# A change to a kernel

A Trainium2 kernel in Tile for eight cores. Each change is traced through the code before it is run; then its result is given, and at the end why.

## The inputs

From the reference program:

~~~python
kernel_name = 'mk_recurrent_d1_jaxref_r4_8e75fa'
~~~

The reference program's inputs, by name, type and shape, before any split over the cores:

~~~text
L0_attn_x: bfloat16 [8, 1024, 256]
L0_attn_Wq: bfloat16 [256, 256]
L0_attn_Wk: bfloat16 [256, 256]
L0_attn_Wv: bfloat16 [256, 256]
L0_attn_Wo: bfloat16 [256, 256]
L0_attn_rel_emb: bfloat16 [32, 16]
L0_ffn_router_weight: bfloat16 [8, 256]
L0_ffn_gate_up_proj: bfloat16 [8, 512, 256]
L0_ffn_down_proj: bfloat16 [8, 256, 256]
~~~

## The kernel

This version passes the check below.

~~~python
from contextlib import ExitStack
import numpy as np
import ml_dtypes
from math import log
import concourse.bass as bass
from concourse import mybir
F32 = mybir.dt.float32
BF = mybir.dt.bfloat16
I32 = mybir.dt.int32
U32 = mybir.dt.uint32
ACT = mybir.ActivationFunctionType
ALU = mybir.AluOpType
AX = mybir.AxisListType
BFN = ml_dtypes.bfloat16
S, D, H, HD, E, F = 1024, 256, 16, 16, 8, 256
NT = S // 128
NSL = 23
RW = 258
MESH = ("core_a", "core_b", "hbm")
GROUP = [list(range(8))]
def input_shard_spec():
    return {
        "L0_attn_x": (MESH, None, None),
        "L0_ffn_gate_up_proj": (MESH, None, None),
        "L0_ffn_down_proj": (MESH, None, None),
    }
def _rope_table():
    inv = 1.0 / 10000.0 ** (np.arange(0, HD, 2, dtype=np.float32) / HD)
    fr = np.outer(np.arange(S, dtype=np.float32), inv)
    emb = np.concatenate([fr, fr], -1)
    blk = np.concatenate([np.cos(emb).T, np.sin(emb).T], 0)
    return np.tile(blk, (4, 1)).astype(np.float32)
def _buckets():
    rp = np.arange(256)
    large = 16 + (np.log(np.maximum(rp.astype(np.float32), 1.0) / np.float32(16)) / np.float32(log(8)) * np.float32(16)).astype(np.int32)
    return np.where(rp < 16, rp, np.minimum(large, 31))
def _bias_onehot():
    b = _buckets()
    o = np.zeros((33, 384), np.float32)
    for j in range(383):
        d = j - 127
        if d < 0:
            o[32, j] = 1.0
        else:
            o[b[d], j] += 1.0
            o[31, j] -= 1.0
    return o
def _dupsum():
    r = np.arange(128)
    return ((r[:, None] // 32 == r[None] // 32) & (r[:, None] % 16 == r[None] % 16)).astype(np.float32)
def _bf_consts():
    i = np.eye(128, dtype=np.float32)
    u = np.triu(np.ones((128, 128), np.float32), 1)
    return np.concatenate([i, i[::-1], _dupsum(), u, np.ones((128, 128), np.float32)], 1).astype(BFN)
def _row_ids():
    t = np.arange(NT)[None, :, None] * 128 + np.arange(128)[:, None, None]
    return (t + 1024 * np.arange(2)[None, None, :]).astype(np.int32)
def _small_consts():
    e = np.arange(8, dtype=np.float32)
    t = np.arange(24, dtype=np.float32)
    return np.tile(np.concatenate([e, t])[None], (128, 1)).astype(np.float32)
def kernel(tc, ins, outs):
    nc = tc.nc
    x = ins["L0_attn_x"]
    out = outs[0]
    c_bf = nc.inline_tensor(_bf_consts(), name="c_bf")
    c_rope = nc.inline_tensor(_rope_table(), name="c_rope")
    c_oh = nc.inline_tensor(_bias_onehot().astype(BFN), name="c_bias_onehot")
    c_rid = nc.inline_tensor(_row_ids().reshape(128, 16), name="c_rid")
    c_sm = nc.inline_tensor(_small_consts(), name="c_small")
    eb_dram = nc.dram_tensor("eb_scratch", [16, 384], BF)
    xg_d = nc.dram_tensor("xg_scratch", [NSL * 128, RW], BF)
    y_d = nc.dram_tensor("y_scratch", [2 * S, D], BF)
    PE, AC, DV, PO, SP = (mybir.EngineType.PE, mybir.EngineType.Activation, mybir.EngineType.DVE, mybir.EngineType.Pool, mybir.EngineType.SP)
    with (
        tc.sbuf_pool(name="const", bufs=1) as cp,
        tc.sbuf_pool(name="keep", bufs=1) as kp,
        tc.sbuf_pool(name="tmp", bufs=2) as tp,
        tc.psum_pool(name="psS", bufs=2) as pS,
        tc.psum_pool(name="psA", bufs=1) as pA,
        tc.psum_pool(name="psM", bufs=3) as pM,
    ):
        def misc(dt=F32):
            t = pM.tile([128, 512], F32, tag="m")
            return t if dt == F32 else t[:].bitcast(BF)
        xb = kp.tile([128, NT, D], BF, name="xb")
        xr = x[0].rearrange("(t p) d -> p t d", p=128)
        cbf = cp.tile([128, 640], BF, name="cbf")
        ident, flip, dup, utri, ones = (cbf[:, i * 128:(i + 1) * 128] for i in range(5))
        wraw = {}
        for nm in ("Wq", "Wk", "Wv", "Wo"):
            wraw[nm] = cp.tile([128, 2, D], BF, name="w_" + nm)
        def loadw(eng, nm):
            eng.dma_start(out=wraw[nm][:], in_=ins["L0_attn_" + nm][:, :].rearrange("(b p) n -> p b n", p=128))
        gu = cp.tile([128, 4, D], BF, name="gu")
        dn = cp.tile([128, 2, F], BF, name="dn")
        rw = cp.tile([E, D], BF, name="rw")
        rope = [cp.tile([128, 512], F32, name="rope%d" % n) for n in range(2)]
        oh = cp.tile([33, 384], BF, name="oh")
        rel = cp.tile([33, H], BF, name="rel")
        sm = cp.tile([128, 32], F32, name="sm")
        rid = cp.tile([128, 16], I32, name="rid")
        fill = cp.tile([128, RW], BF, name="fill")
        xn = kp.tile([128, NT, 2, RW], BF, name="xn")
        KZ = [[kp.tile([128, 4, 512], BF, name="KZ%d%d" % (g, n)) for n in range(2)] for g in range(4)]
        xnT = [kp.tile([128, 2, 512], BF, name="xnT%d" % n) for n in range(2)]
        xnR = [kp.tile([128, 2, 512], BF, name="xnR%d" % n) for n in range(2)]
        QT = [[kp.tile([128, 512], BF, name="QT%d%d" % (g, n)) for n in range(2)] for g in range(4)]
        VA = [kp.tile([128, H, 17], BF, name="VA%d" % t) for t in range(NT)]
        EB = [kp.tile([128, 4, 256], BF, name="EB%d" % g) for g in range(4)]
        wall = kp.tile([128, 8, 1536], BF, name="wall", tag="big")
        wmine = kp.tile([128, 1536], BF, name="wmine")
        G = [kp.tile([128, D], F32, name="G%d" % t) for t in range(NT)]
        ctx = [kp.tile([128, 2, D], BF, name="ctx%d" % i) for i in range(4)]
        ymine = kp.tile([128, NT, D], BF, name="ymine")
        yy = kp.tile([128, 2, NT, D], BF, name="yy")
        mh = kp.tile([128, NT], F32, name="mh")
        nc.vector.memset(rel[:], -30000.0)
        nc.gpsimd.memset(mh[:], -0.5)
        nc.gpsimd.memset(fill[:], 2.0)
        nc.sync.dma_start(out=xb[:, 0:4, :], in_=xr[:, 0:4, :])
        nc.scalar.dma_start(out=cbf[:], in_=c_bf[:, :])
        loadw(nc.sync, "Wq")
        loadw(nc.scalar, "Wk")
        nc.sync.dma_start(out=rel[0:32, :], in_=ins["L0_attn_rel_emb"][:, :])
        nc.scalar.dma_start(out=oh[:], in_=c_oh[:, :])
        nc.scalar.dma_start(out=xb[:, 4:8, :], in_=xr[:, 4:8, :])
        nc.sync.dma_start(out=rope[0][:], in_=c_rope[:, 0:512])
        loadw(nc.scalar, "Wv")
        nc.sync.dma_start(out=rw[:], in_=ins["L0_ffn_router_weight"][:, :])
        nc.sync.dma_start(out=gu[:], in_=ins["L0_ffn_gate_up_proj"][0].rearrange("(b p) d -> p b d", p=128))
        nc.sync.dma_start(out=dn[:], in_=ins["L0_ffn_down_proj"][0].rearrange("(b p) d -> p b d", p=128))
        nc.sync.dma_start(out=sm[:], in_=c_sm[:, :])
        nc.sync.dma_start(out=rid[:], in_=c_rid[:, :])
        nc.sync.dma_start(out=xg_d[:, :].rearrange("(s p) d -> p s d", p=128), in_=fill[:].unsqueeze(1).to_broadcast([128, NSL, RW]))
        nc.vector.memset(KZ[0][0][:], 0.0)
        nc.vector.memset(KZ[1][0][:], 0.0)
        nc.gpsimd.memset(KZ[2][0][:].bitcast(F32), 0.0)
        nc.gpsimd.memset(KZ[3][0][:].bitcast(F32), 0.0)
        pb = misc()
        nc.tensor.matmul(pb[0:16, 0:384], lhsT=rel[:], rhs=oh[:], start=True, stop=True)
        eb0 = tp.tile([16, 384], BF, name="eb0", bufs=1)
        nc.scalar.activation(eb0[:], pb[0:16, 0:384], ACT.Exp)
        nc.scalar.dma_start(out=eb_dram[:, :], in_=eb0[:])
        def padded(nm):
            wp = cp.tile([128, 2, H, 4, 8], BF, name="p_" + nm)
            wv = wraw[nm][:].rearrange("p b (h u e) -> p b h u e", h=H, u=2)
            for b in range(2):
                nc.gpsimd.tensor_copy(wp[:, b, :, 0:2, :], wv[:, b])
                nc.gpsimd.tensor_scalar(wp[:, b, :, 2, :], wv[:, b, :, 1, :], -1.0, 0.0, ALU.mult, ALU.add)
                nc.gpsimd.tensor_copy(wp[:, b, :, 3, :], wv[:, b, :, 0, :])
            return wp[:].rearrange("p b h u e -> p b (h u e)")
        lnt = {}
        def ln_stats(hf):
            st = tp.tile([128, 4, 6], F32, name="st%d" % hf, bufs=1)
            mv = tp.tile([128, 4, 2], F32, name="mv%d" % hf, bufs=1)
            ve = tp.tile([128, 4], F32, name="ve%d" % hf, bufs=1)
            rstd = tp.tile([128, 4], F32, name="rstd%d" % hf, bufs=1)
            for i in range(4):
                nc.vector.bn_stats(st[:, i, :], xb[:, 4 * hf + i, :])
            for i in range(4):
                nc.vector.bn_aggr(mv[:, i, :], st[:, i, :])
            nc.vector.tensor_scalar(ve[:], mv[:, :, 1], 1e-5, None, ALU.add)
            nc.gpsimd.tensor_tensor(rstd[:], ve[:], mh[:, 0:4], ALU.pow)
            lnt[hf] = (mv, rstd)
        def ln_apply(hf):
            mv, rstd = lnt[hf]
            for i in range(4):
                t = 4 * hf + i
                nc.vector.tensor_scalar(xn[:, t, 0, 0:256], xb[:, t, :], mv[:, i, 0:1], rstd[:, i:i + 1], ALU.subtract, ALU.mult)
            for db in range(2):
                px = misc(BF)
                for i in range(4):
                    nc.tensor.transpose(px[:, i * 128:(i + 1) * 128], xn[:, 4 * hf + i, 0, db * 128:(db + 1) * 128], ident)
                nc.vector.tensor_copy(xnT[hf][:, db, :], px[:, 0:512])
            for db in range(2):
                nc.gpsimd.tensor_copy(xnR[hf][:, db, :].rearrange("p (t q) -> p t q", t=4), rev(xnT[hf][:, db, :]))
        def rev(ap):
            return bass.AP(ap.tensor, ap.offset + 127, [list(ap.ap[0]), [128, 4], [-1, 128]])
        def qk(g, n):
            pk = misc()
            for b in range(2):
                nc.tensor.matmul(pk[:], lhsT=wkp[:, b, g * 128:(g + 1) * 128], rhs=rev(xnT[n][:, b, :]), start=b == 0, stop=b == 1)
            ka = tp.tile([128, 512], BF, name="ka")
            nc.vector.tensor_tensor(ka[:].rearrange("p (t q) -> p t q", t=4), pk[:].rearrange("p (t q) -> p t q", t=4), rev(rope[n][:]), ALU.mult)
            pq = misc()
            for b in range(2):
                nc.tensor.matmul(pq[:], lhsT=wqp[:, b, g * 128:(g + 1) * 128], rhs=xnT[n][:, b, :], start=b == 0, stop=b == 1)
            nc.vector.scalar_tensor_tensor(QT[g][n][:], pq[:], 0.25, rope[n][:], ALU.mult, ALU.mult)
            yield
            pd = misc()
            nc.tensor.matmul(pd[:], lhsT=dup, rhs=ka[:], start=True, stop=True)
            if (g, n) == (0, 0):
                for j in range(4):
                    (nc.scalar.copy if j < 2 else nc.vector.tensor_copy)(KZ[g][n][32 * j:32 * j + 32, j, :], pd[32 * j:32 * j + 32, :])
            else:
                kd = tp.tile([128, 512], BF, name="kd")
                (nc.scalar.copy if n == 0 else nc.vector.tensor_copy)(kd[:], pd[:])
                for j in range(4):
                    nc.sync.dma_start(out=KZ[g][n][32 * j:32 * j + 32, j, :], in_=kd[32 * j:32 * j + 32, :])
            yield
        def vproj(t):
            pv = misc()
            for b in range(2):
                nc.tensor.matmul(pv[:, 0:256], lhsT=xnR[t // 4][:, b, (t % 4) * 128:(t % 4) * 128 + 128], rhs=wraw["Wv"][:, b, :], start=b == 0, stop=b == 1)
            (nc.scalar.copy if t < 4 else nc.vector.tensor_copy)(VA[t][:, :, 0:16], pv[:, 0:256].rearrange("p (h e) -> p h e", h=H))
        S_, A_ = {}, {}
        units = [(qb, g, kt) for g in range(4) for qb in (0, 1) for kt in range(2 * qb + 2)]
        units += [(qb, g, kt) for qb in (2, 3) for g in range(4) for kt in range(2 * qb + 2)]
        def geo(u):
            qb, g, kt = u
            q0 = max(kt * 128, qb * 256)
            return q0, qb * 256 + 256 - q0, q0 - kt * 128
        def scores(i):
            qb, g, kt = units[i]
            q0, w, c0 = geo(units[i])
            s = pS.tile([128, 4, 256], F32, tag="s")
            qo = q0 % 512
            for j in range(4):
                nc.tensor.matmul(s[:, j, 0:w], lhsT=KZ[g][kt // 4][:, j, (kt % 4) * 128:(kt % 4) * 128 + 128], rhs=QT[g][qb // 2][:, qo:qo + w], start=True, stop=True)
            S_[i] = s
        def expo(i):
            qb, g, kt = units[i]
            q0, w, c0 = geo(units[i])
            P = tp.tile([128, 4, 256], BF, tag="P", bufs=5)
            s = S_[i]
            nc.scalar.activation(P[:, :, 0:w], s[:, :, 0:w], ACT.Exp)
            S_[i] = P
        def nearby(i):
            qb, g, kt = units[i]
            q0, w, c0 = geo(units[i])
            P = S_[i]
            if c0 < 256:
                nw = min(256 - c0, w)
                nc.vector.tensor_tensor(P[:, :, 0:nw], P[:, :, 0:nw], EB[g][:, :, c0:c0 + nw], ALU.mult)
        def values(i):
            qb, g, kt = units[i]
            q0, w, c0 = geo(units[i])
            P = S_.pop(i)
            if kt == 0:
                A_[qb, g] = pA.tile([128, 2, 4, 17], F32, tag="acc", name="acc")
            acc = A_[qb, g]
            first = kt == 0
            for qt in range(2):
                qa = qb * 256 + qt * 128
                if qa < q0:
                    continue
                for j in range(4):
                    pvm = nc.tensor.matmul(acc[:, qt, j, :], lhsT=P[:, j, qa - q0: qa - q0 + 128], rhs=VA[kt][:, 4 * g + j, :], start=first, stop=(kt == qb * 2 + qt), skip_group_check=True)
                    first = False
            return pvm
        def norm(i):
            qb, g, kt = units[i]
            if kt != 2 * qb + 1:
                return
            av = tp.tile([128, 2, 4, 17], F32, tag="av")
            nc.vector.tensor_copy(av[:], A_.pop((qb, g))[:])
            rec = tp.tile([128, 2, 4], F32, tag="rec")
            nc.vector.reciprocal(rec[:], av[:, :, :, 16])
            (nc.gpsimd if qb == 2 else nc.vector).tensor_tensor(ctx[qb][:, :, 64 * g:64 * g + 64].rearrange("p t (j e) -> p t j e", j=4), av[:, :, :, 0:16], rec[:].unsqueeze(3).to_broadcast([128, 2, 4, 16]), ALU.mult)
        def final(t):
            qb, qt = t // 2, t % 2
            pcb = misc(BF)
            for b in range(2):
                nc.tensor.transpose(pcb[:, b * 128:(b + 1) * 128], ctx[qb][:, qt, b * 128:(b + 1) * 128], ident)
            yield
            cT = tp.tile([128, 2, 128], BF, tag="cT")
            nc.vector.tensor_copy(cT[:], pcb[:, 0:256].rearrange("p (b q) -> p b q", b=2))
            yield
            ps = misc()
            for b in range(2):
                nc.tensor.matmul(ps[:, 0:256], lhsT=cT[:, b, :], rhs=wraw["Wo"][:, b, :], start=b == 0, stop=b == 1)
            yield
            sg = tp.tile([128, 256], F32, tag="sgf")
            nc.vector.scalar_tensor_tensor(sg[:], ps[:, 0:256], 0.5, G[t][:], ALU.mult, ALU.mult)
            (nc.vector if qb == 3 else nc.gpsimd).tensor_tensor(ymine[:, t, :], sg[:], xb[:, t, :], ALU.add)
            yield
        def wtrans():
            for db in range(2):
                pt = misc(BF)
                for fb in range(4):
                    nc.tensor.transpose(pt[:, fb * 128:(fb + 1) * 128], gu[:, fb, db * 128:(db + 1) * 128], ident)
                nc.scalar.copy(wmine[:, db * 512:(db + 1) * 512], pt[:, 0:512])
            pt = misc(BF)
            for fb in range(2):
                for hb in range(2):
                    nc.tensor.transpose(pt[:, fb * 256 + hb * 128: fb * 256 + hb * 128 + 128], dn[:, hb, fb * 128:(fb + 1) * 128], ident)
            nc.scalar.copy(wmine[:, 1024:1536], pt[:, 0:512])
        r1 = lambda shape, dt, nm: tp.tile(shape, dt, name=nm, bufs=1)
        sidx = r1([128, 16], U32, "sidx")
        eti = r1([128, 24], I32, "eti")
        w1 = kp.tile([128, NT], F32, name="w1")
        w2 = kp.tile([128, NT], F32, name="w2")
        sm_one = kp.tile([128, E], F32, name="sm_one")
        nc.gpsimd.memset(sm_one[:], 1.0)
        def router():
            prt = misc(BF)
            rwT = tp.tile([128, 2, E], BF, name="rwT", bufs=1)
            for b in range(2):
                nc.tensor.transpose(prt[:, b * 8:b * 8 + 8], rw[:, b * 128:(b + 1) * 128], ident[0:8, 0:8])
            nc.vector.tensor_copy(rwT[:], prt[:, 0:16].rearrange("p (b e) -> p b e", b=2))
            plg = misc()
            for t in range(NT):
                for b in range(2):
                    nc.tensor.matmul(plg[:, t * 8:t * 8 + 8], lhsT=xnT[t // 4][:, b, (t % 4) * 128:(t % 4) * 128 + 128], rhs=rwT[:, b, :], start=b == 0, stop=b == 1)
            lg = r1([128, NT, E], F32, "lg")
            nc.vector.tensor_copy(lg[:], plg[:, 0:64].rearrange("p (t e) -> p t e", t=NT))
            srt = r1([128, NT, 8], F32, "srt")
            ix = r1([128, NT, 8], U32, "ix")
            for t in range(NT):
                nc.vector.max(srt[:, t, :], lg[:, t, :])
                nc.vector.max_index(ix[:, t, :], srt[:, t, :], lg[:, t, :])
            yield
            ixf = r1([128, NT, 2], F32, "ixf")
            nc.vector.tensor_copy(ixf[:], ix[:, :, 0:2])
            pick = r1([128, NT, 2, E], BF, "pick")
            nc.vector.tensor_tensor(pick[:].rearrange("p t k e -> p (t k) e"), ixf[:].rearrange("p t k -> p (t k)").unsqueeze(2).to_broadcast([128, 16, 8]),
                                    sm[:, 0:8].unsqueeze(1).to_broadcast([128, 16, 8]), ALU.is_equal)
            both = r1([128, NT, E], BF, "both")
            nc.vector.tensor_tensor(both[:], pick[:, :, 0, :], pick[:, :, 1, :], ALU.add)
            yield
            prk = misc()
            rk = prk[:, 0:72].rearrange("p (t e) -> p t e", e=8)
            nc.tensor.matmul(rk[:, 0:8, :], lhsT=utri, rhs=both[:], start=True, stop=False, skip_group_check=True)
            for t in range(NT):
                nc.tensor.matmul(rk[:, t + 1:9, :], lhsT=ones, rhs=both[:, t, :].unsqueeze(1).to_broadcast([128, 8 - t, E]), start=False, stop=t == NT - 1, skip_group_check=True)
            yield
            ni = r1([128, E], I32, "ni")
            nc.vector.tensor_scalar(ni[:], rk[:, 8, :], 127.0, None, ALU.add)
            ns = r1([128, E], I32, "ns")
            nc.vector.tensor_scalar(ns[:], ni[:], 7, None, ALU.logical_shift_right)
            nf = r1([128, E], F32, "nf")
            nc.vector.tensor_copy(nf[:], ns[:])
            end = r1([128, E], F32, "end")
            nc.vector.tensor_tensor_scan(end[:], sm_one[:], nf[:], 0.0, ALU.mult, ALU.add)
            beg = r1([128, E], F32, "beg")
            nc.vector.tensor_tensor(beg[:], end[:], nf[:], ALU.subtract)
            nc.vector.tensor_scalar(beg[:], beg[:], 128.0, None, ALU.mult)
            slot = r1([128, NT, E], F32, "slot")
            nc.vector.tensor_tensor(slot[:], rk[:, 0:8, :], beg[:].unsqueeze(1).to_broadcast([128, NT, E]), ALU.add)
            sel = r1([128, NT, 2, E], F32, "sel")
            nc.vector.tensor_tensor(sel[:], pick[:], slot[:].unsqueeze(2).to_broadcast([128, NT, 2, E]), ALU.mult)
            sid = r1([128, NT, 2], F32, "sid")
            nc.vector.tensor_reduce(sid[:], sel[:], AX.X, ALU.add)
            nc.vector.tensor_copy(sidx[:], sid[:].rearrange("p t k -> p (t k)"))
            yield
            cmpt = r1([128, 24, E], F32, "cmpt")
            nc.vector.tensor_tensor(cmpt[:], end[:].unsqueeze(1).to_broadcast([128, 24, E]), sm[:, 8:32].unsqueeze(2).to_broadcast([128, 24, E]), ALU.is_le)
            etf = r1([128, 24], F32, "etf")
            nc.vector.tensor_reduce(etf[:], cmpt[:], AX.X, ALU.add)
            nc.vector.tensor_scalar(eti[:], etf[:], 7.0, None, ALU.min)
            dd = r1([128, NT], F32, "dd")
            nc.vector.tensor_tensor(dd[:], srt[:, :, 1], srt[:, :, 0], ALU.subtract)
            ee = r1([128, NT], F32, "ee")
            nc.scalar.activation(ee[:], dd[:], ACT.Exp)
            wden = r1([128, NT], F32, "wden")
            nc.vector.tensor_scalar(wden[:], ee[:], 2.0, 2.0, ALU.mult, ALU.add)
            nc.vector.reciprocal(w1[:], wden[:])
            nc.vector.tensor_tensor(w2[:], w1[:], ee[:], ALU.mult)
        def scatter():
            scat = []
            for t in range(NT):
                for k in range(2):
                    i = nc.gpsimd.indirect_dma_start(
                        out=xg_d[:, :], out_offset=bass.IndirectOffsetOnAxis(ap=sidx[:, 2 * t + k:2 * t + k + 1], axis=0),
                        in_=xn[:, t, k, :], in_offset=None)
                    for p in scat:
                        tc.declare_no_dep(i.ins, p.ins, reason="slots are distinct")
                    scat.append(i)
            return scat[-1]
        xgs_, wst_, xgT_, pg_, hT_, py_ = {}, {}, {}, {}, {}, {}
        def moe_load(ti):
            if ti >= NSL:
                return
            if ti % 2 == 0:
                nn = min(2, NSL - ti)
                xgs = tp.tile([128, 2, RW], BF, tag="xgs", bufs=4)
                nc.sync.dma_start(out=xgs[:, 0:nn, :], in_=xg_d[128 * ti:128 * ti + 128 * nn, :].rearrange("(s p) d -> p s d", p=128))
                xgs_[ti // 2] = xgs
            wst = tp.tile([128, 1536], BF, tag="wst", bufs=4)
            er = nc.sync.value_load(eti[0:1, ti:ti + 1], min_val=0, max_val=7)
            nc.sync.dma_start(out=wst[:], in_=wall[:, bass.ds(er, 1), :].rearrange("p o f -> p (o f)"))
            wst_[ti] = wst
        def moe_xt(ti):
            if ti >= NSL:
                return
            nn = min(2, NSL - ti)
            pt = misc(BF)
            for i in range(nn):
                for db in range(2):
                    nc.tensor.transpose(pt[:, (2 * i + db) * 128:(2 * i + db) * 128 + 128], xgs_[ti // 2][:, i, db * 128:(db + 1) * 128], ident)
            xgT = tp.tile([128, 4, 128], BF, tag="xgT", bufs=2)
            nc.vector.tensor_copy(xgT[:, 0:2 * nn, :], pt[:, 0:256 * nn].rearrange("p (i q) -> p i q", q=128))
            xgT_[ti // 2] = xgT
        def moe_gu(ti):
            pg = misc()
            wst, xgT = wst_[ti], xgT_[ti // 2]
            for fb in range(4):
                for b in range(2):
                    nc.tensor.matmul(pg[:, fb * 128:(fb + 1) * 128], lhsT=wst[:, b * 512 + fb * 128: b * 512 + fb * 128 + 128], rhs=xgT[:, 2 * (ti % 2) + b, :], start=b == 0, stop=b == 1)
            th = tp.tile([128, 256], BF, tag="th", bufs=2)
            nc.scalar.activation(th[:], pg[:, 0:256], ACT.Tanh, scale=0.5)
            pg_[ti] = (pg, th)
        def moe_act(ti):
            pg, th = pg_.pop(ti)
            ga = tp.tile([128, 256], F32, tag="ga", bufs=2)
            nc.vector.scalar_tensor_tensor(ga[:], th[:], 1.0, pg[:, 0:256], ALU.add, ALU.mult)
            hT = tp.tile([128, 2, 128], BF, tag="hT", bufs=2)
            nc.vector.tensor_tensor(hT[:].rearrange("p b q -> p (b q)"), ga[:], pg[:, 256:512], ALU.mult)
            hT_[ti] = hT
        yscat = []
        def moe_down(ti):
            if ti % 2 == 0:
                py_[ti // 2] = misc()
            py = py_[ti // 2]
            hT, wst = hT_.pop(ti), wst_.pop(ti)
            o = 256 * (ti % 2)
            for fb in range(2):
                nc.tensor.matmul(py[:, o:o + 256], lhsT=hT[:, fb, :], rhs=wst[:, 1024 + fb * 256:1024 + fb * 256 + 256], start=fb == 0, stop=fb == 1)
        def moe_out(pr):
            nn = min(2, NSL - 2 * pr)
            ysb = tp.tile([128, 2, D], BF, tag="ysb", bufs=3)
            nc.vector.tensor_copy(ysb[:, 0:nn, :], py_.pop(pr)[:, 0:256 * nn].rearrange("p (i d) -> p i d", i=nn))
            for i in range(nn):
                w = nc.gpsimd.indirect_dma_start(
                    out=y_d[:, :], out_offset=bass.IndirectOffsetOnAxis(ap=xgs_[pr][:, i, 256:258].bitcast(U32), axis=0),
                    in_=ysb[:, i, :], in_offset=None, bounds_check=2 * S - 1, oob_is_err=False)
                for p in yscat:
                    tc.declare_no_dep(w.ins, p.ins, reason="rows are distinct")
                yscat.append(w)
        def readback():
            for t in range(0, NT, 2):
                for k in range(2):
                    nc.sync.dma_start(out=yy[:, k, t:t + 2], in_=y_d[k * S + t * 128:k * S + t * 128 + 256, :].rearrange("(t p) d -> p t d", p=128))
        z_ = {}
        def mix0(t):
            z1 = tp.tile([128, D], F32, tag="z1", bufs=3)
            nc.gpsimd.tensor_scalar(z1[:], yy[:, 0, t, :], w1[:, t:t + 1], 0.0, ALU.mult, ALU.add)
            z_[t] = z1
        def mix1(t):
            z = tp.tile([128, D], F32, tag="z", bufs=3)
            nc.vector.scalar_tensor_tensor(z[:], yy[:, 1, t, :], w2[:, t:t + 1], z_[t][:], ALU.mult, ALU.add)
            z_[t] = z
        def mixt(t):
            tz = tp.tile([128, D], F32, tag="tz", bufs=3)
            nc.scalar.activation(tz[:], z_[t][:], ACT.Tanh, scale=0.5)
            z_[t] = (z_[t], tz)
        def mix2(t):
            z, tz = z_.pop(t)
            nc.vector.scalar_tensor_tensor(G[t][:], tz[:], 1.0, z[:], ALU.add, ALU.mult)
        wqp = padded("Wq")
        ln_stats(0)
        wkp = padded("Wk")
        for g in range(4):
            nc.sync.dma_start(out=EB[g][:], in_=bass.AP(eb_dram, 384 * 4 * g, [[1, 128], [384, 4], [1, 256]]))
        nc.sync.dma_start(out=rope[1][:], in_=c_rope[:, 512:1024])
        loadw(nc.sync, "Wo")
        for t in range(NT):
            nc.gpsimd.memset(VA[t][:, :, 16:17], 1.0)
        def run(gen):
            for _ in gen:
                pass
        ln_apply(0)
        run(qk(0, 0))
        vproj(0)
        vproj(1)
        ln_stats(1)
        ln_apply(1)
        wtrans()
        with tc.collective(replica_groups=GROUP, shared_outs=[wall[:]], sems=1) as cc:
            (recv,) = cc.sems
            cc.remote_dma_broadcast_einops(wall[:], wmine[:], remote_sem=recv, repeat="R p f -> S p R f")
            for t in range(NT):
                nc.gpsimd.tensor_copy(xn[:, t, 1, 0:256], xn[:, t, 0, 0:256])
                nc.gpsimd.tensor_copy(xn[:, t, :, 256:258].bitcast(I32), rid[:, 2 * t:2 * t + 2].unsqueeze(2))
            run(router())
            last = scatter()
            with tc.issue_after(last.ins):
                cc.wait_inc(recv, 16, acquire=[wall[:]])
        for g in range(4):
            nc.gpsimd.memset(KZ[g][1][:].bitcast(F32), 0.0)
        N = len(units)
        HALF = 24
        gate = None
        for i in range(HALF):
            if i % 6 == 0 and i:
                run(qk(i // 6, 0))
            if i == 2:
                vproj(2)
                vproj(3)
            scores(i)
            expo(i)
            nearby(i)
            gate = values(i)
            norm(i)
        for g in range(4):
            vproj(4 + g)
            run(qk(g, 1))
        yall = kp.tile([128, 4, 8, 2 * D], BF, name="yall", tag="big")
        outv = out[:, :, :].rearrange("r (t p) d -> t p r d", p=128)
        ships = ExitStack()
        cc_ = []
        def ship(qb):
            if not cc_:
                cc_.append(ships.enter_context(tc.collective(replica_groups=GROUP, shared_outs=[yall[:]], sems=4)))
            cc_[0].remote_dma_broadcast_einops(yall[:, qb], ymine[:, 2 * qb:2 * qb + 2, :].rearrange("p t d -> p (t d)"), remote_sem=cc_[0].sems[qb], repeat="R p f -> S p R f")
        def land(qb):
            cc_[0].wait_inc(cc_[0].sems[qb], 16, acquire=[yall[:, qb]])
            for t in range(2):
                nc.sync.dma_start(out=outv[2 * qb + t], in_=yall[:, qb, :, t * D:(t + 1) * D])
        NP = (NSL + 1) // 2
        dv = {}
        def at(step, eng, f, *a):
            dv.setdefault((step, eng), []).append((f, a))
        def moe_down2(p):
            if 2 * p + 1 < NSL:
                moe_down(2 * p + 1)
        B0 = 0
        for p in range(NP):
            b = B0 + 2 * p
            at(b - 1, "pe", moe_xt, 2 * p)
            at(b - 3, "sp", moe_load, 2 * p)
            at(b - 2, "sp", moe_load, 2 * p + 1)
            at(b, "pe", moe_gu, 2 * p)
            at(b + 1, "dv", moe_act, 2 * p)
            at(b + 1, "pe2", moe_down, 2 * p)
            if 2 * p + 1 < NSL:
                at(b + 1, "pe", moe_gu, 2 * p + 1)
                at(b + 2, "dv", moe_act, 2 * p + 1)
                at(b + 2, "pe2", moe_down, 2 * p + 1)
            at(b + 3, "dv0", moe_out, p)
        b = B0 + 2 * NP + 2
        at(b, "sp", readback)
        m0 = b + 6
        for t in range(NT):
            at(m0 + t, "dv", mix0, t)
            at(m0 + t + 1, "dv", mix1, t)
            at(m0 + t + 1, "pe", mixt, t)
            at(m0 + t + 3, "dv", mix2, t)
        f0 = m0 + 3
        fin = {t: final(t) for t in range(NT)}
        for t in range(6):
            for k, e in enumerate(("pe", "dv", "pe", "dv")):
                at(f0 + t + (k + 1) // 2, e, next, fin[t])
            if t % 2:
                at(f0 + t + 4, "po", ship, t // 2)
                at(f0 + t + 9, "po", land, t // 2)
        def do(step, eng):
            for f, a in dv.get((step, eng), ()):
                f(*a)
        with tc.manual_schedule(engines={PE, AC, DV, PO, SP}):
            for st_ in range(-3, 0):
                for e in ("sp", "dv", "pe"):
                    do(st_, e)
            scores(HALF)
            M = N - HALF
            for k in range(M + 2):
                i = HALF + k
                do(k, "sp")
                if k + 1 < M:
                    scores(i + 1)
                do(k, "dv0")
                do(k, "dv")
                if k < M:
                    expo(i)
                do(k, "pe")
                if k >= 2:
                    values(i - 2)
                do(k, "pe2")
                if 1 <= k <= M:
                    nearby(i - 1)
                if k >= 2:
                    norm(i - 2)
                do(k, "po")
            last = max(q for q, _ in dv)
            for q in range(M + 2, last + 1):
                for e in ("sp", "dv", "pe", "po"):
                    do(q, e)
            for _ in range(4):
                for t in (6, 7):
                    next(fin[t])
            ship(3)
            land(3)
            ships.close()
~~~

## The check

Each version is built for the chip and then run in the instruction-level simulator with its race detector on. The run must end, and the outputs must be finite and agree with the reference within bounds. A version can fail by a data race, a semaphore race, a deadlock, NaN or inf, wrong values, a read of memory that it has not written, or a refusal by the build. The simulator fills memory that was never written with NaN and refuses most reads of bytes that still belong to an earlier tile. Tile gives a tile its slot at its first write; tiles of one tag take their slots in the order in which the code first writes them, while other ready work may be reordered; a deadlock over slots is found when the kernel is built. The race detector takes semaphore waits and drains, with what follows from them, as order. Queue order serves between TensorE's matmuls and transposes, except in the row-tile case below; on another engine it does not order a compute instruction's write after an earlier compute instruction's read, whatever the distance. It also counts as data races, when nothing orders them, two engines on one PSUM bank and 32-partition quadrant, reads included; two matmuls from different row tiles of one tiling mode into one bank and quadrant; and two Pool instructions in which different Q7 cores both read or both write the same 16 partitions, the cores being counted from each operand's start partition. A wait on an engine's compute instruction covers its earlier compute instructions. Most reads of SBUF or PSUM bytes last written under another tensor's name are refused, padding included.

## Change 1, to the kernel above

~~~diff
--- before.py
+++ after.py
@@ -369,14 +369,14 @@
                     scat.append(i)
             return scat[-1]
         xgs_, wst_, xgT_, pg_, hT_, py_ = {}, {}, {}, {}, {}, {}
+        def moe_rows(p):
+            nn = min(2, NSL - 2 * p)
+            xgs = tp.tile([128, 2, RW], BF, tag="xgs", bufs=4)
+            nc.sync.dma_start(out=xgs[:, 0:nn, :], in_=xg_d[256 * p:256 * p + 128 * nn, :].rearrange("(s p) d -> p s d", p=128))
+            xgs_[p] = xgs
         def moe_load(ti):
             if ti >= NSL:
                 return
-            if ti % 2 == 0:
-                nn = min(2, NSL - ti)
-                xgs = tp.tile([128, 2, RW], BF, tag="xgs", bufs=4)
-                nc.sync.dma_start(out=xgs[:, 0:nn, :], in_=xg_d[128 * ti:128 * ti + 128 * nn, :].rearrange("(s p) d -> p s d", p=128))
-                xgs_[ti // 2] = xgs
             wst = tp.tile([128, 1536], BF, tag="wst", bufs=4)
             er = nc.sync.value_load(eti[0:1, ti:ti + 1], min_val=0, max_val=7)
             nc.sync.dma_start(out=wst[:], in_=wall[:, bass.ds(er, 1), :].rearrange("p o f -> p (o f)"))
@@ -405,7 +405,7 @@
             pg, th = pg_.pop(ti)
             ga = tp.tile([128, 256], F32, tag="ga", bufs=2)
             nc.vector.scalar_tensor_tensor(ga[:], th[:], 1.0, pg[:, 0:256], ALU.add, ALU.mult)
-            hT = tp.tile([128, 2, 128], BF, tag="hT", bufs=2)
+            hT = tp.tile([128, 2, 128], BF, tag="hT", bufs=3)
             nc.vector.tensor_tensor(hT[:].rearrange("p b q -> p (b q)"), ga[:], pg[:, 256:512], ALU.mult)
             hT_[ti] = hT
         yscat = []
@@ -493,6 +493,8 @@
             nearby(i)
             gate = values(i)
             norm(i)
+        for ti in range(4):
+            moe_load(ti)
         for g in range(4):
             vproj(4 + g)
             run(qk(g, 1))
@@ -519,32 +521,35 @@
         for p in range(NP):
             b = B0 + 2 * p
             at(b - 1, "pe", moe_xt, 2 * p)
-            at(b - 3, "sp", moe_load, 2 * p)
-            at(b - 2, "sp", moe_load, 2 * p + 1)
+            at(b - 3, "sp", moe_rows, p)
+            if p >= 2:
+                at(b - 2, "sp", moe_load, 2 * p)
+                at(b - 1, "sp", moe_load, 2 * p + 1)
             at(b, "pe", moe_gu, 2 * p)
             at(b + 1, "dv", moe_act, 2 * p)
-            at(b + 1, "pe2", moe_down, 2 * p)
+            at(b + 2, "pe2", moe_down, 2 * p)
             if 2 * p + 1 < NSL:
                 at(b + 1, "pe", moe_gu, 2 * p + 1)
                 at(b + 2, "dv", moe_act, 2 * p + 1)
-                at(b + 2, "pe2", moe_down, 2 * p + 1)
-            at(b + 3, "dv0", moe_out, p)
-        b = B0 + 2 * NP + 2
+                at(b + 3, "pe2", moe_down, 2 * p + 1)
+            at(b + 4, "dv0", moe_out, p)
+        b = B0 + 2 * NP + 3
         at(b, "sp", readback)
         m0 = b + 6
+        fin = {t: final(t) for t in range(NT)}
         for t in range(NT):
-            at(m0 + t, "dv", mix0, t)
-            at(m0 + t + 1, "dv", mix1, t)
-            at(m0 + t + 1, "pe", mixt, t)
-            at(m0 + t + 3, "dv", mix2, t)
-        f0 = m0 + 3
-        fin = {t: final(t) for t in range(NT)}
-        for t in range(6):
-            for k, e in enumerate(("pe", "dv", "pe", "dv")):
-                at(f0 + t + (k + 1) // 2, e, next, fin[t])
-            if t % 2:
-                at(f0 + t + 4, "po", ship, t // 2)
-                at(f0 + t + 9, "po", land, t // 2)
+            u = m0 + t // 2
+            at(u - 1, "dv", mix0, t)
+            at(u, "dv", mix1, t)
+            at(u, "pe", mixt, t)
+            at(u + 2, "dv", mix2, t)
+            if t < 6:
+                u += 1
+                for k, e in enumerate(("pe", "dv", "pe", "dv")):
+                    at(u + (k + 1) // 2, e, next, fin[t])
+                if t % 2:
+                    at(u + 3, "po", ship, t // 2)
+                    at(u + 9, "po", land, t // 2)
         def do(step, eng):
             for f, a in dv.get((step, eng), ()):
                 f(*a)
~~~

### Trace

1. Hunks in order.
 - `moe_rows(p)` is split out of `moe_load`: the xgs load (tag "xgs", bufs=4) now has its own SP entry. `moe_load` keeps wst (tag "wst", bufs=4), the eti register load and the read of `wall`.
 - hT goes from bufs=2 to bufs=3.
 - Four `moe_load` calls are hoisted before the `vproj(4 + g)` loop, ahead of the `yall` tile, which shares tag "big" with `wall`.
 - Step table: rows at b-3; loads from p=2 on at b-2 and b-1; moe_down at b+2 and b+3; moe_out at b+4; readback one step later.
 - Tail table: mix0, mix1, mixt, mix2 and final now advance two tiles per step (`u = m0 + t // 2`); tags z1, z, tz (bufs=3), cT, sgf (bufs=2) and "m" are touched. Ship and land move too.

2. Hoisted loads. Do ti=0..3 read written bytes? eti comes from `nc.vector.tensor_scalar(eti[:], etf[:], 7.0, None, ALU.min)` inside `run(router())`, which is earlier in the code. `wall` is acquired by `cc.wait_inc(recv, 16, acquire=[wall[:]])`, also earlier. The names are unchanged. The four wst tiles fill exactly four slots, and all reads of `wall` still precede or order with yall's first write through the "big" slot's release. Closed.

3. wst slots afterwards. Load 4 (p=2, b=4) sits at step 2 on SP and needs wst 0, whose last reader is moe_down(0) at step 2, "pe2". SP waits for PE; PE up to that point needs only gu(2) (wst 2, hoisted) and xt. Load 5 sits at step 3 against moe_down(1) at step 3. Middle trip p=6 (b=12): load 12 at step 10 against moe_down(8), whose b=8 gives step 10. Last: load 22 at step 20 against moe_down(18) at step 20. Consumers: gu(2p) at b and gu(2p+1) at b+1, two steps after their loads. SP waits on PE, and PE does not wait on a load issued after that wait, so there is no cycle here.

4. xgs. Rows(p) at 2p-3 needs the slot of p-4, last read by moe_out(p-4) at 2(p-4)+4 = 2p-4, a step earlier. p=11: nn = min(2, 1) = 1, rows 2816 to 2943 of 2944. In bounds.

5. hT and PSUM "m" in the MoE steps. hT(2p) is written at b+1 and read at b+2; hT(2p+1) is written at b+2, ahead of that read; hT(2p+2) comes at b+3. At most two are live, so three slots suffice. For "m" (3 slots), step b: moe_out(p-2) and act(2p-1) free theirs, then pg(2p) and py(p-1) make two. Step b+1: act(2p) frees one, then pg(2p+1) and the xt tile make three, and the xt copy frees one. moe_out(p) at b+4 follows downs at b+2 and b+3, and precedes py(p+1) at b+4 "pe2". Fits. moe_out(11) lands at 26 and readback at b = 24 + 3 = 27, behind it.

6. Tail table with numbers: m0 = 27 + 6 = 33. N = 24 + 24 + 32 = 80, M = 56, so steps 32 onward are still inside the k loop, and inside `tc.manual_schedule(engines={PE, AC, DV, PO, SP})`, which by its use fixes each named engine's order as written.
 - Step 32, "dv": mix0(0), mix0(1): z1 tiles 0 and 1.
 - Step 33, "dv": mix1(0), mix1(1) write z tiles 0 and 1; mix0(2), mix0(3) reuse z1 slots freed by those mix1. "pe": mixt(0), mixt(1) write tz 0 and 1.
 - Step 34, "dv": mix1(2), mix1(3), then mix0(4), mix0(5). "pe": mixt(2), mixt(3), behind the first entries of final(0) and final(1).
 - Step 35, "dv": mix2(0), mix2(1), and so on.

7. Do three z slots hold this? `z = tp.tile([128, D], F32, tag="z", bufs=3)` is written by `nc.vector.scalar_tensor_tensor(z[:], ...)` in mix1. Its last reader is `nc.vector.scalar_tensor_tensor(G[t][:], tz[:], 1.0, z[:], ...)` in mix2, at `at(u + 2, "dv", mix2, t)`. z0 and z1' (tiles of t=0, 1) are taken at step 33 and not free until mix2 at step 35. mix1(2) at step 34 takes the third slot. mix1(3), still at step 34, is the fourth z with none free: it must wait for mix2(0). Both are VectorE instructions and mix2(0) stands behind mix1(3) in that queue; the Trainium skill gives VectorE as strict FIFO. mix1(3) therefore waits for an instruction that cannot start before it.

8. Check against the earlier table: mix1(t) at m0+t+1 and mix2(t) at m0+t+3. At step m0+3 the list has mix2(0) inserted before mix1(2), so at most two z tiles are held when a third is asked for. The pairing raised the live count to four while bufs stayed at 3.

9. Could the order of entries within step 34 rescue it? The dv list of step 34 receives nothing from t=0 or t=1: their mix2 goes to step 35, and their first final entry on dv goes to u+1 with u=34, also 35. Nothing that frees z comes before mix1(3). Reordering by the scheduler is excluded for DV by the manual schedule.

10. tz has the same count: mixt(3) at step 34 needs a fourth tz. That is ScalarE waiting on mix2(0) on VectorE; it closes a cycle only if VectorE, ahead of mix2(0), needs later ScalarE work, such as in the step-34 `nearby`. `nearby(i - 1)` uses an expo already issued, so it adds nothing certain.

11. Remaining places: finals at step 35 ask for ps0, ps1, pcb2, pcb3, four "m" tiles over three slots. PE would wait for sg(0) on VectorE at step 36; the norm between them has i-2 = 57, unit kt=1 of qb=3, and returns early. Not a cycle by itself. Ships and lands follow their finals' last entries: for t=1, sg is at step 36 and ship at 37.

12. Weighing: the load shifts, hT and MoE PSUM tiles hold. The certain fault is the fourth z tile on VectorE at step 34, met on every schedule that keeps VectorE in written order, and a slot cycle is found when the kernel is built. The forecast is a deadlock over tag "z".

Verdict before the run: it deadlocks (chance of passing: 4 in 100).

### Result

The version deadlocked.

~~~text
concourse.bass_interp.DeadlockException: Deadlock detected!
Tile z_2458 (needed by I-2459, InstTensorScalarPtr from kernel.py::442) is waiting for a slot of tag 'z' (without tag= or offset=, a tile's tag is its name) of pool 'tmp' (bufs=3); all of that tag's slots are held by z_2428, z_2430, z_2456.
Tile z1_2500 (needed by I-2501, InstTensorScalarPtr from kernel.py::438) is waiting for a slot of tag 'z1' (without tag= or offset=, a tile's tag is its name) of pool 'tmp' (bufs=3); all of that tag's slots are held by z1_2434, z1_2460, z1_2462.
If the tiles on a line above must be live at the same time, raise bufs= for their tag or give some of them another tag.
Core 0, ins I-2475, InstActivation from kernel.py::446 deadlocked waiting for instruction I-2459, InstTensorScalarPtr from kernel.py::442 to complete in instruction I-2475
Core 0, ins I-2490, InstTensorScalarPtr from kernel.py::450 deadlocked waiting for instruction I-2459, InstTensorScalarPtr from kernel.py::442 to start in instruction I-2490
Core 0, ins I-2492, InstTensorCopy from kernel.py::268 deadlocked waiting for instruction I-2490, InstTensorScalarPtr from kernel.py::450 to start in instruction I-2492
Core 0, ins I-2493, InstTensorScalarPtr from kernel.py::450 deadlocked waiting for instruction I-2492, InstTensorCopy from kernel.py::268 to start in instruction I-2493
Core 0, ins I-2495, InstTensorCopy from kernel.py::268 deadlocked waiting for instruction I-2493, InstTensorScalarPtr from kernel.py::450 to start in instruction I-2495
Core 0, ins I-2495, InstTensorCopy from kernel.py::268 deadlocked waiting for instruction I-2492, InstTensorCopy from kernel.py::268 to start in instruction I-2495
Core 0, ins I-2497, InstTensorScalarPtr from kernel.py::442 deadlocked waiting for instruction I-2459, InstTensorScalarPtr from kernel.py::442 to start in instruction I-2497
[cut]
~~~

## Trying a fix

Step 7 found it: z_2458 is the output of `mix1(3)`, whose three "z" slots are held by z_2428, z_2430 and z_2456. z1_2500 is `mix0(6)`, stuck behind it. Running `mix2` one step earlier frees "z" and step 10's "tz" without extra SBUF. The message is cut.

~~~diff
--- before.py
+++ after.py
@@ -543,5 +543,5 @@
             at(u, "dv", mix1, t)
             at(u, "pe", mixt, t)
-            at(u + 2, "dv", mix2, t)
+            at(u + 1, "dv", mix2, t)
             if t < 6:
                 u += 1
~~~

At step 34 `mix2(0)` and `mix2(1)` are listed before `mix1(2)`, and their `mixt` stand at step 33, so at most two z and two tz tiles are live. G[0] is ready before its step 36 reader. The risk is tag "m": the fourth tile of step 35 waits for sg(0) at step 36, and of step 36 for sg(2) at step 37; the norms between are for units 57 and 58 and return early. No space is added. Chance of passing: 88 in 100.

The patched version passed the check.

The pass confirms that the build no longer deadlocks and that the tight "m" slots of steps 35 and 36 hold; it was not run on a chip. The patch cures the fault and keeps the pairing of tiles. It gives up one step of distance between `mixt` and `mix2`. "stuck behind it" is loose: `mix0(6)` is a Pool instruction, waiting for the z1 tile that `mix1(3)` has yet to read. No other place needs mending.

## Why change 1 failed

A tile's slot comes free after its last use, here a read, so once all slots of a tag are held, the instruction that frees one cannot stand, in the same hand-ordered queue, behind the one that asks for it. That rule follows from the check's slot rule and the fixed order, and the message's "to start" waits fit it. In the earlier table one tile advanced per step and `mix2(0)` shared step m0 + 3 with `mix1(2)`, so three slots were enough in either order of those two. With two tiles per step, `mix1(3)` asked for a fourth slot a step before any `mix2`.

On a chip. The build stops while the instructions are being ordered, so no program exists and nothing reaches a chip.

The trace in hindsight. Step 7 decided it, with step 9 closing the escape. Recounts of steps 3 to 5, 8, 10 and 11 agree with the printed table: m0 = 33, M = 56, and unit 57 is kt=1 of qb=3. The pass of the patched version bears out step 11's reading of the "m" tiles, since those entries were left in place. Two points rested on inference: which z1 slots step 6's tiles take (a third was still free, so `mix0(2)` and `mix0(3)` need not both reuse a freed one, as step 6 has it), and the fixed order of `tc.manual_schedule`, which the "to start" waits support. Step 10's tz doubt was not tested separately, because moving `mix2` frees both tags earlier.

To carry over. When a hand-ordered pipeline is changed to take more tiles per step or to hold them longer, recount for each tag the tiles live between first write and last use. Compare that with bufs in the exact list order of the step, since the freeing instruction may stand behind the one that needs the slot.
